# A change to a kernel

A Trainium2 kernel in raw Bass. Each change is traced through the code before it is run; then its result is given, and at the end why.

## The inputs

The reference program's inputs, by name, type and shape:

~~~text
L0_attn_a_x: float32 [4, 2048, 256]
L0_attn_a_W: float32 [256, 256]
L0_attn_a_b: float32 [256]
L0_attn_b_Wq: float32 [1024, 256]
L0_attn_b_bq: float32 [1024]
L0_attn_b_Wk: float32 [1024, 256]
L0_attn_b_bk: float32 [1024]
L0_attn_b_Wv: float32 [1024, 256]
L0_attn_b_bv: float32 [1024]
L0_attn_b_Wo: float32 [256, 1024]
L0_attn_b_bo: float32 [256]
L0_ffn_W_r: float32 [256, 256]
L0_ffn_W_k: float32 [256, 256]
L0_ffn_W_v: float32 [256, 256]
L0_ffn_mu_r: float32 [256]
L0_ffn_mu_k: float32 [256]
~~~

## The kernel

This version passes the check below. Parts that the changes do not touch are left out, as marked.

~~~python
from contextlib import ExitStack
import concourse.bass as bass
import numpy as np
from concourse import mybir
F32 = mybir.dt.float32
F32R = mybir.dt.float32r
F16 = mybir.dt.float16
BF16 = mybir.dt.bfloat16
U32 = mybir.dt.uint32
ALU = mybir.AluOpType
ACT = mybir.ActivationFunctionType
AX = mybir.AxisListType
P = 128
BATCH, SEQ, C = 4, 2048, 256
NBLK = BATCH * SEQ // P
BPB = SEQ // P
CK = C // P
EPS = 1e-5
HEADS, HD = 16, 64
QKV = HEADS * HD
GROUP = 4
NG = HEADS // GROUP
# ... lines 23 to 30 left out
class Need:
    def __init__(self, eng):
        self.eng = eng
    def __call__(self, sem, count):
        if not isinstance(count, int) or count > 0:
            self.eng.wait_ge(sem, count)
def identity(nc, pool, tile, made, n=1):
    nc.gpsimd.memset(tile[:, :], 0.0).then_inc(made, 1)
    pool.wait_ge(made, n)
    nc.gpsimd.affine_select(out=tile[:, :], in_=tile[:, :], compare_op=ALU.not_equal, fill=1.0,
                            base=0, pattern=[[-1, P]], channel_multiplier=1).then_inc(made, 1)
def ffn_constants(nc, stack):
# ... lines 43 to 100 stand in the diff
        valued = sem("valued")
        stats_made = sem("stats_made")
        mv_made = sem("mv_made")
        veps_made = sem("veps_made")
        rstd_made = sem("rstd_made")
# ... lines 106 to 116 stand in the diff
        r_done = sem("r_done")
        gate_made = sem("gate_made")
# ... lines 119 to 124 stand in the diff
            ba = sb("ba", [P, C])
            vb = sb("vb", [P, BATCH, C])
            value_in = sem("value_in")
# ... lines 128 to 296 stand in the diff
            if value is not None:
                for b in range(BATCH):
# ... lines 299 to 360 stand in the diff
            if value is not None:
                act_e.dma_start(wa[:, :, :], value_wt.rearrange("(k p) c -> p k c", p=P)).then_inc(wa_in, 16)
                act_e.dma_start(ba[:, :], value_b.partition_broadcast(P)).then_inc(wa_in, 16)
            if weights is not None:
                wr_t, wk_t, wv_t, mu_r, mu_k = weights
                for w, ap in ((WR, wr_t), (WK, wk_t)):
                    act_e.dma_start(w_raw[:, w, :, :], ap.rearrange("(k p) c -> p k c", p=P)).then_inc(consts, 16)
                act_e.dma_start(mu[:, R, :], mu_r).then_inc(consts, 16)
                act_e.dma_start(mu[:, K, :], mu_k).then_inc(consts, 16)
                act_e.dma_start(w_v[:, :, :], wv_t.rearrange("(k p) c -> p k c", p=P)).then_inc(wv_in, 16)
                act_e.wait_ge(consts, 16 * 4)
                nc.scalar.activation(w_h[:, :, :, :], w_raw[:, :, :, :], ACT.Copy).then_inc(w_high, 1)
            if value is not None:
                act_e.wait_ge(va_t, BATCH)
# ... lines 375 to 447 stand in the diff
                for b in range(BATCH):
                    for k in range(CK):
                        last = nc.tensor.matmul((k_ps, v_ps)[b // 2][:, b % 2, 0:C],
# ... lines 451 to 512 stand in the diff
        def sb(what, shape, dt=F32):
            return held.enter_context(nc.sbuf_tensor(f"pre_{what}", shape, dt))
        def sem(what):
            return sems.enter_context(nc.semaphore(f"pre_{what}"))
        self.nc = nc
        self.sources = (wq_t, wk_t, wv_t, wo_t)
        self.bias_sources = (bq, bk)
        self.raw = sb("raw", [P, 4, CK * QKV])
        self.w_h = sb("w_h", [P, CK, 3 * QKV], F16)
        self.w_l = sb("w_l", [P, CK, 3 * QKV], F16)
        self.wo_h = sb("wo_h", [P, QKV // P, C], F16)
        self.wo_l = sb("wo_l", [P, QKV // P, C], F16)
        self.bias = sb("bias", [P, 2, QKV // P])
# ... lines 526 to 533 left out
        self.spill = nc.dram_tensor("w_max_of_partitions", (P, 4), F32, kind="Internal").ap()
        self.raw_in = sem("raw_in")
        self.w_maxed = sem("w_maxed")
        self.spilled = sem("spilled")
        self.all_in = sem("all_in")
        self.chain = sem("chain")
# ... lines 540 to 556 stand in the diff
    def target(self, n):
        if n == self.ON:
            return (self.wo_h[:, :, :].rearrange("p a c -> p (a c)"), self.wo_l[:, :, :].rearrange("p a c -> p (a c)"),
# ... lines 560 to 579 stand in the diff
                                    ALU.max).then_inc(self.chain, 1)
            dve.wait_ge(self.chain, 2)
            nc.vector.tensor_scalar(w_pow[:, :].bitcast(U32), self.w_top[:, :].bitcast(U32), EXPONENT, None,
                                    ALU.bitwise_and).then_inc(self.chain, 1)
            dve.wait_ge(self.chain, 3)
            nc.vector.tensor_scalar(w_pow[:, 0:2], w_pow[:, 0:2], S_LEAST, 1.0 / W_TOP, ALU.max, ALU.mult)
            nc.vector.tensor_scalar(w_pow[:, 2:3], w_pow[:, 2:3], O_LEAST, 1.0 / W_TOP, ALU.max, ALU.mult)
            nc.vector.tensor_scalar(w_pow[:, 3:4], w_pow[:, 3:4], O_LEAST, 1.0 / O_TOP, ALU.max,
                                    ALU.mult).then_inc(self.chain, 1)
            dve.wait_ge(self.chain, 4)
            nc.vector.reciprocal(w_up[:, :], w_pow[:, :]).then_inc(self.w_upped, 1)
            dve.wait_ge(self.w_upped, 1)
            nc.vector.tensor_scalar(self.bias[:, 0, :], self.bias[:, 0, :], w_up[:, 0:1], None, ALU.mult)
# ... lines 593 to 610 stand in the diff
    SB = 4
    NS = NBLK // SB
    SPB = SEQ // (SB * P)
    STEPS = NS * NG
    WCOLS = QKV // P
    VE = HD + 1
    HI, LO = 0, 1
    TERMS = ((HI, HI), (HI, LO), (LO, HI))
    QC, KC, VC = 0, QKV, 2 * QKV
    SLOTS = NG + 2 * SB
    HB = 4
    def sem(what):
        return sems.enter_context(nc.semaphore(f"at_{what}"))
    with ExitStack() as mem:
        def sb(what, shape, dt=F32):
            return mem.enter_context(nc.sbuf_tensor(f"at_{what}", shape, dt))
# ... lines 627 to 630 left out
        bias = pre.bias
# ... lines 632 to 640 left out
        stats = sb("stats", [P, SB, 6])
        mv = sb("mv", [P, SB, 2])
        veps = sb("veps", [P, SB])
        rstd = sb("rstd", [P, SB])
        shift = sb("shift", [P, SB])
        power = sb("power", [P, SB])
        eps = sb("eps", [P, SB])
        x_halves = sb("x_halves", [P, 2, SB, C], F16)
        xt = sb("xt", [P, 2, 2, SB, CK, P], F16)
# ... lines 650 to 670 left out
        made = sem("made")
# ... lines 672 to 678 left out
        stored = [sem("stored0"), sem("stored1")]
        stats_made = sem("stats_made")
        mv_made = sem("mv_made")
        veps_made = sem("veps_made")
        rstd_made = sem("rstd_made")
        shift_made = sem("shift_made")
        xn_made = sem("xn_made")
# ... lines 686 to 688 left out
        k_done = [sem("k_first_done"), sem("k_second_done")]
        q_done = [sem("q_first_done"), sem("q_second_done")]
        v_done = [sem("v_first_done"), sem("v_second_done")]
# ... lines 692 to 714 left out
        x_made = sem("x_made")
# ... lines 716 to 719 left out
        def step(t):
# ... lines 721 to 732 left out
        def _(sp):
# ... lines 734 to 762 left out
            def load_tables(S):
                if big(S):
# ... lines 765 to 767 left out
                    at = SB * P * (S % SPB)
# ... lines 769 to 774 left out
            def store(i):
                if step(i):
                    sp.wait_ge(x_made, i + 1)
                    sp.dma_start(x_out[:, i, :], x_res[:, i % 2, :]).then_inc(stored[i % 2], 16)
# ... lines 779 to 797 left out
        def _(pool):
# ... lines 799 to 807 left out
            for kind, half, rule in ((0, 1, until), (1, 0, past), (1, 1, until)):
                part = masks[:, kind, half * P:(half + 1) * P]
# ... lines 810 to 846 left out
            def inverse_std(S):
                if big(S):
                    pool.wait_ge(mv_made, 2 * (S + 1))
                    need(xn_made, S)
                    nc.gpsimd.tensor_tensor(veps[:, :], mv[:, :, 1], eps[:, :], ALU.add).then_inc(veps_made, 1)
                    pool.wait_ge(veps_made, S + 1)
                    nc.gpsimd.tensor_tensor(rstd[:, :], veps[:, :], power[:, :], ALU.pow).then_inc(rstd_made, 1)
# ... lines 854 to 933 left out
            def moments(S, part):
                if big(S):
                    dve.wait_ge(ln_in, 16 * (S + 1))
                    for blk in (2 * part, 2 * part + 1):
                        last = nc.vector.bn_stats(stats[:, blk, :], x_ln[:, blk, :])
                    last.then_inc(stats_made, 1)
                    dve.wait_ge(stats_made, 2 * S + part + 1)
                    need(rstd_made, S)
                    for blk in (2 * part, 2 * part + 1):
                        last = nc.vector.bn_aggr(mv[:, blk, :], stats[:, blk, :])
                    last.then_inc(mv_made, 1)
            def shift_of(S):
                if big(S):
                    dve.wait_ge(rstd_made, S + 1)
                    need(xn_made, S)
                    nc.vector.scalar_tensor_tensor(shift[:, :], mv[:, :, 0], -1.0, rstd[:, :], ALU.mult,
                                                   ALU.mult).then_inc(shift_made, 1)
# ... lines 951 to 1075 left out
            def normalize(S):
                if big(S):
                    act.wait_ge(shift_made, S + 1)
                    for blk in range(SB):
                        last = nc.scalar.activation(x_ln[:, blk, :], x_ln[:, blk, :], ACT.Identity,
                                                    bias=shift[:, blk:blk + 1], scale=rstd[:, blk:blk + 1])
                    last.then_inc(xn_made, 1)
# ... lines 1083 to 1142 left out
            def keys_of(t, half):
                if step(t):
                    r = t // NG % 2
                    pe.wait_ge(xt_in[r], xt_ready(t // NG))
                    need(v_low[half], t)
                    project(r, KC + t % NG * 2 * P, half, k_done[half])
# ... lines 1149 to 1226 left out
        tiles = ffn_constants(nc, sems)
# ... lines 1228 to 1267 left out
~~~

## The check

Each version is built for the chip and then run in the instruction-level simulator with its race detector on. The run must end, and the outputs must be finite and agree with the reference within bounds. A version can fail by a data race, a semaphore race, a deadlock, NaN or inf, wrong values, a read of memory that it has not written, or a refusal by the build. The simulator fills memory that was never written with NaN and refuses most reads of bytes that still belong to an earlier tile. The race detector takes semaphore waits and drains, with what follows from them, as order. Queue order serves between TensorE's matmuls and transposes, except in the row-tile case below; on another engine it does not order a compute instruction's write after an earlier compute instruction's read, whatever the distance. It also counts as data races, when nothing orders them, two engines on one PSUM bank and 32-partition quadrant, reads included; two matmuls from different row tiles of one tiling mode into one bank and quadrant; and two Pool instructions in which different Q7 cores both read or both write the same 16 partitions, the cores being counted from each operand's start partition. A wait on an engine's compute instruction covers its earlier compute instructions. Most reads of SBUF or PSUM bytes last written under another tensor's name are refused, padding included.

## Change 1, to the kernel above

~~~diff
--- before.py
+++ after.py
@@ -43,58 +43,61 @@
     def sb(what, shape, dt=F32):
         return stack.enter_context(nc.sbuf_tensor(f"ffn_{what}", shape, dt))
     return (sb("w_h", [P, 2, CK, C], F32R), sb("w_l", [P, 2, CK, C], F32R), sb("w_v", [P, CK, C]),
-            sb("mu", [P, 2, CK]), sb("ident", [P, P]))
+            sb("mu", [P, 2, CK]), sb("mu_rest", [P, 2, CK]), sb("ident", [P, P]))
 def ffn_phase(nc, sems, name, x_in, x_out, tiles, weights=None, value=None, side=None):
     CB = 4
     N = CB * P
     CHUNKS = NBLK // CB
     CPB = CHUNKS // BATCH
-    SLOTS = 4
+    SLOTS = 6
+    AHEAD = 4
     R, K = 0, 1
     HIGH, LOW = 0, 1
     TERMS = ((HIGH, HIGH), (LOW, HIGH), (HIGH, LOW))
+    RUN = range(-AHEAD, CHUNKS + 1)
+    BEHIND_NTH = {(K, 1): 0, (R, 1): 1, (R, 0): 2, (K, 0): 3}
+    BEHIND_LAST = (3, 1)
+    MIX_NTH = {(K, 1): 0, (R, 1): 1, (K, 0): 2, (R, 0): 3}
+    MATRIX_NTH = {K: 0, R: 1}
     def sem(what):
         return sems.enter_context(nc.semaphore(f"{name}_{what}"))
+    def done(c, nth=0, of=1):
+        return of * c + nth + 1
+    def last_first(c, h):
+        return done(c, 1 - h, 2)
+    def real(c):
+        return 0 <= c < CHUNKS
     with ExitStack() as mem:
         def sb(what, shape, dt=F32):
             return mem.enter_context(nc.sbuf_tensor(f"{name}_{what}", shape, dt))
         def bank(what):
             return mem.enter_context(nc.psum_tensor(f"{name}_{what}", [P, 2, 512], F32))
-        if value is not None:
-            x_raw = sb("x_raw", [P, 2, CB, C])
         x = sb("x", [P, SLOTS, CB, C])
-        x_new = sb("x_new", [P, 2, CB, C])
-        xn = sb("xn", [P, CB, C])
-        stats = sb("stats", [P, CB, 6])
-        mv = sb("mv", [P, CB, 2])
-        veps = sb("veps", [P, CB])
-        rstd = sb("rstd", [P, CB])
-        shift = sb("shift", [P, CB])
+        xn = sb("xn", [P, 2, CB, C])
+        stats = sb("stats", [P, 2, CB, 6])
+        mv = sb("mv", [P, 2, CB, 2])
+        veps = sb("veps", [P, 2, CB])
+        rstd = sb("rstd", [P, 2, CB])
+        shift = sb("shift", [P, 2, CB])
         power = sb("power", [P, CB])
         eps = sb("eps", [P, CB])
-        carrier = sb("carrier", [P, 1])
-        xt = sb("xt", [P, 2, CK, N + 1])
-        zero = sb("zero", [P, CK, 1])
-        step = sb("step", [P, CK, N])
+        zero = sb("zero", [P, 2, CK, 1])
+        behind = sb("behind", [P, 2, CK, 2 * N + 1])
         mix = sb("mix", [P, 2, CK, N])
-        mix_h = sb("mix_h", [P, 2, CK, N], F32R)
-        mix_l = sb("mix_l", [P, 2, CK, N], F32R)
+        mix_h = sb("mix_h", [P, 2, 2, CK, N], F32R)
+        mix_l = sb("mix_l", [P, 2, 2, CK, N], F32R)
         relu = sb("relu", [P, CK, N])
         act = sb("act", [P, 2, CK, N])
-        gate = sb("gate", [P, 2, 2 * C])
-        gated = sb("gated", [P, 2, 2 * C])
-        if weights is not None:
-            w_raw = sb("w_raw", [P, 2, CK, C])
-        w_h, w_l, w_v, mu, ident = tiles
+        gate = sb("gate", [P, 2, 2, 2 * C])
+        gated = sb("gated", [P, 2, 2, 2 * C])
+        w_h, w_l, w_v, mu, mu_rest, ident = tiles
         WR, WK = range(2)
         t_ps = bank("t_ps")
         k_ps = bank("k_ps")
         r_ps = bank("r_ps")
         v_ps = bank("v_ps")
-        load = [sem(f"load{s}") for s in range(2 if value is not None else SLOTS)]
-        stored = [sem(f"stored{s}") for s in range(2)]
-        consts = sem("consts")
-        ident_made = sem("ident_made")
+        moved = [sem(f"x{s}_moved") for s in range(SLOTS)]
+        ready = sem("ready")
         wv_in = sem("wv_in")
         w_high = sem("w_high")
         w_low = sem("w_low")
@@ -106,11 +109,11 @@
         shift_made = sem("shift_made")
         xn_made = sem("xn_made")
         t_done = sem("t_done")
-        xt_made = sem("xt_made")
-        step_made = sem("step_made")
+        edge_made = sem("edge_made")
+        behind_made = sem("behind_made")
         mix_made = sem("mix_made")
-        mixh_made = sem("mixh_made")
-        mixl_made = sem("mixl_made")
+        high_made = sem("high_made")
+        low_made = sem("low_made")
         k_done = sem("k_done")
         relu_made = sem("relu_made")
         act_made = sem("act_made")
@@ -119,6 +122,11 @@
         v_done = sem("v_done")
         gated_made = sem("gated_made")
         x_made = sem("x_made")
+        READY = 3 if weights is None else 5
+        if weights is not None:
+            w_raw = sb("w_raw", [P, 2, CK, C])
+            consts = sem("consts")
+            rest_made = sem("rest_made")
         if value is not None:
             value_wt, value_b = value
             wa = sb("wa", [P, CK, C])
@@ -128,169 +136,94 @@
             wa_in = sem("wa_in")
             va_stats = sem("va_stats")
             va_mv = sem("va_mv")
+            va_veps = sem("va_veps")
             va_rstd = sem("va_rstd")
             va_xn = sem("va_xn")
             va_t = sem("va_t")
             va_xt = sem("va_xt")
             va_done = sem("va_done")
             vb_made = sem("vb_made")
-            value_now = sb("value_now", [P, C])
-            value_now_made = sem("value_now_made")
+        def loads(c):
+            return 32 * (c // SLOTS) + 16
+        def stores(c):
+            return 32 * (c // SLOTS) + 32
         def chunk(ap, c):
-            return ap[:, bass.ts(c, CB), :]
+            return ap[:, c * CB:(c + 1) * CB, :]
+        def halved(tile, c, h):
+            return tile[:, c % SLOTS, 2 * h:2 * h + 2, :].rearrange("p a c -> p (a c)")
         block = mem.enter_context(nc.Block())
-        def over_batches(body):
-            def run(eng):
-                body(eng, 0)
-                with eng.Fori(1, BATCH - 1) as b:
-                    body(eng, b)
-                body(eng, BATCH - 1)
-            return run
-        def before(b, s):
-            return not isinstance(b, int) or b * CPB + s > 0
-        def remain(b, s, ahead):
-            return not isinstance(b, int) or b * CPB + s + ahead < CHUNKS
         @block.sync
         def _(sp):
             need = Need(sp)
             if value is not None:
-                for b in range(BATCH):
-                    sp.dma_start(xn[:, b, :], x_in[1, b * BPB, :].partition_broadcast(P)).then_inc(value_in, 16)
-            def fetch(c, s):
-                if value is None:
-                    sp.dma_start(x[:, s, :, :], chunk(x_in, c)).then_inc(load[s], 16)
-                else:
-                    sp.dma_start(x_raw[:, s % 2, :, :], chunk(x_in, c)).then_inc(load[s % 2], 16)
-            for s in range(SLOTS if value is None else 2):
-                fetch(s, s)
-            if value is not None:
-                for s in range(2, 4):
-                    sp.wait_ge(valued, s - 1)
-                    fetch(s, s)
-            if side is not None:
-                side.sync_load(sp)
-            def store(c, s):
-                sp.dma_start(chunk(x_out, c), x_new[:, s % 2, :, :]).then_inc(stored[s % 2], 16)
-            def batch(sp, b):
-                for s in range(CPB):
-                    c = b * CPB + s
-                    if before(b, s):
-                        sp.wait_ge(x_made, c)
-                        store(c - 1, s + 1)
-                    if value is not None and remain(b, s, 4):
-                        sp.wait_ge(valued, c + 3)
-                        fetch(c + 4, s)
-                    if value is None and before(b, s) and remain(b, s, 3):
-                        fetch(c + 3, (s + 3) % SLOTS)
-                    if side is not None and isinstance(b, int):
-                        side.sync(sp, b, s)
-            over_batches(batch)(sp)
-            sp.wait_ge(x_made, CHUNKS)
-            store(CHUNKS - 1, 1)
-            for s in range(2):
-                sp.wait_ge(stored[s], 16 * CHUNKS // 2)
+                sp.dma_start(xn[:, 0, :, :], x_in[1, 0:NBLK:BPB, :].partition_broadcast(P)).then_inc(value_in, 16)
+            def fetch(c):
+                if real(c):
+                    need(moved[c % SLOTS], stores(c - SLOTS))
+                    sp.dma_start(x[:, c % SLOTS, :, :], chunk(x_in, c)).then_inc(moved[c % SLOTS], 16)
+            def store(c):
+                if real(c):
+                    sp.wait_ge(x_made, last_first(c, 0))
+                    sp.dma_start(chunk(x_out, c), x[:, c % SLOTS, :, :]).then_inc(moved[c % SLOTS], 16)
+            for c in RUN:
+                store(c - 1)
+                fetch(c + AHEAD)
+                if side is not None:
+                    side.sync(sp, c)
+            for c in range(CHUNKS - SLOTS, CHUNKS):
+                sp.wait_ge(moved[c % SLOTS], stores(c))
         @block.gpsimd
         def _(pool):
             need = Need(pool)
-            nc.gpsimd.memset(power[:, :], -0.5).then_inc(ident_made, 1)
-            nc.gpsimd.memset(eps[:, :], EPS)
-            nc.gpsimd.memset(zero[:, :, :], 0.0).then_inc(ident_made, 1)
+            nc.gpsimd.memset(power[:, :], -0.5).then_inc(ready, 1)
+            nc.gpsimd.memset(eps[:, :], EPS).then_inc(ready, 1)
+            nc.gpsimd.memset(zero[:, :, :, :], 0.0).then_inc(ready, 1)
             if weights is not None:
-                identity(nc, pool, ident, ident_made, 3)
-            pool.wait_ge(ident_made, 2)
-            def inverse_std(n, made):
-                nc.gpsimd.tensor_tensor(veps[:, :], mv[:, :, 1], eps[:, :], ALU.add).then_inc(veps_made, 1)
-                pool.wait_ge(veps_made, n)
-                nc.gpsimd.tensor_tensor(rstd[:, :], veps[:, :], power[:, :], ALU.pow).then_inc(made, 1)
-            first = 1 if value is not None else 0
+                identity(nc, pool, ident, ready, 4)
+            pool.wait_ge(ready, 3)
             if value is not None:
                 pool.wait_ge(va_mv, 1)
-                inverse_std(1, va_rstd)
-            def next_value(b):
-                if value is not None:
-                    nc.gpsimd.tensor_copy(value_now[:, :], vb[:, b, :]).then_inc(value_now_made, 1)
-            def take(b, slot, loads):
-                if value is None:
-                    return
-                pool.wait_ge(load[slot % 2], 16 * loads)
-                pool.wait_ge(value_now_made, b + 1)
-                row = value_now[:, :].unsqueeze(1).broadcast_to([P, CB, C])
-                nc.gpsimd.tensor_tensor(x[:, slot, :, :], x_raw[:, slot % 2, :, :], row,
-                                        ALU.add).then_inc(valued, 1)
+                nc.gpsimd.tensor_tensor(veps[:, 1, :], mv[:, 1, :, 1], eps[:, :], ALU.add).then_inc(va_veps, 1)
+                pool.wait_ge(va_veps, 1)
+                nc.gpsimd.tensor_tensor(rstd[:, 1, :], veps[:, 1, :], power[:, :], ALU.pow).then_inc(va_rstd, 1)
             def std_of(c):
-                pool.wait_ge(mv_made, c + 1)
-                need(xn_made, c)
-                inverse_std(c + 1 + first, rstd_made)
-            def step_of(c, s):
-                pool.wait_ge(xt_made, c + 1)
-                need(mix_made, 2 * c)
-                for k in range(CK):
-                    nc.gpsimd.tensor_tensor(step[:, k, :], xt[:, s % 2, k, 1:N + 1], xt[:, s % 2, k, 0:N],
-                                            ALU.subtract).then_inc(step_made, 1)
-            if value is not None:
-                pool.wait_ge(vb_made, 1)
-            next_value(0)
-            take(0, 0, 1)
-            std_of(0)
-            take(0, 1, 1)
-            step_of(0, 0)
-            std_of(1)
-            take(0, 2, 2)
-            def add_gated(c, s):
-                need(stored[s % 2], 16 * (c // 2) if isinstance(c, int) else 8 * (c - s % 2))
-                for h in range(2):
-                    pool.wait_ge(gated_made, 2 * c + h + 1)
-                    flat = lambda tile: tile.rearrange("p (h a) c -> p h (a c)", h=2)[:, h]
-                    last = nc.gpsimd.tensor_tensor(flat(x_new[:, s % 2, :, :]), flat(x[:, s % SLOTS, :, :]),
-                                                   gated[:, h, :], ALU.add)
-                last.then_inc(x_made, 1)
-            def batch(pool, b):
-                for s in range(CPB):
-                    c = b * CPB + s
-                    if remain(b, s, 1):
-                        step_of(c + 1, s + 1)
-                    if remain(b, s, 2):
-                        std_of(c + 2)
-                    if remain(b, s, 3) and s == 1 and value is not None:
-                        pool.wait_ge(valued, CPB * (b + 1))
-                    if before(b, s):
-                        add_gated(c - 1, (s + SLOTS - 1) % SLOTS)
-                    if remain(b, s, 3):
-                        ahead = b + (s + 3) // CPB
-                        if s == 1 and value is not None:
-                            next_value(ahead)
-                        if value is not None:
-                            need(x_made, c)
-                        take(ahead, (s + 3) % SLOTS, 2 * ahead + (s + 3) % CPB // 2 + 1)
-            over_batches(batch)(pool)
-            add_gated(CHUNKS - 1, SLOTS - 1)
+                if real(c):
+                    pool.wait_ge(mv_made, c + 1)
+                    need(xn_made, 2 * (c - 1))
+                    nc.gpsimd.tensor_tensor(veps[:, c % 2, :], mv[:, c % 2, :, 1], eps[:, :],
+                                            ALU.add).then_inc(veps_made, 1)
+                    pool.wait_ge(veps_made, c + 1)
+                    nc.gpsimd.tensor_tensor(rstd[:, c % 2, :], veps[:, c % 2, :], power[:, :],
+                                            ALU.pow).then_inc(rstd_made, 1)
+            def add_gated(c, h):
+                if real(c):
+                    pool.wait_ge(gated_made, last_first(c, h))
+                    nc.gpsimd.tensor_tensor(halved(x, c, h), halved(x, c, h), gated[:, c % 2, h, :],
+                                            ALU.add).then_inc(x_made, 1)
+            for c in RUN:
+                std_of(c + 3)
+                add_gated(c, 1)
+                add_gated(c, 0)
         @block.vector
         def _(dve):
             need = Need(dve)
-            def moments(src, n, made):
+            if value is not None:
+                dve.wait_ge(value_in, 16)
                 for j in range(CB):
-                    last = nc.vector.bn_stats(stats[:, j, :], src[:, j, :])
-                last.then_inc(stats_made, 1)
-                dve.wait_ge(stats_made, n)
-                nc.vector.memset(carrier[:, :], 0.0)
+                    last = nc.vector.bn_stats(stats[:, 1, j, :], xn[:, 0, j, :])
+                last.then_inc(va_stats, 1)
+                dve.wait_ge(va_stats, 1)
                 for j in range(CB):
-                    last = nc.vector.bn_aggr(mv[:, j, :], stats[:, j, :])
-                last.then_inc(made, 1)
-            def shift_of(n):
-                dve.wait_ge(rstd_made, n + 1)
-                nc.vector.scalar_tensor_tensor(shift[:, :], mv[:, :, 0], -1.0, rstd[:, :], ALU.mult,
-                                               ALU.mult).then_inc(shift_made, 1)
-            first = 1 if value is not None else 0
-            if value is not None:
-                dve.wait_ge(value_in, 16 * BATCH)
-                moments(xn, 1, va_mv)
+                    last = nc.vector.bn_aggr(mv[:, 1, j, :], stats[:, 1, j, :])
+                last.then_inc(va_mv, 1)
                 dve.wait_ge(va_rstd, 1)
                 for j in range(CB):
-                    last = nc.vector.tensor_scalar(xn[:, j, :], xn[:, j, :], mv[:, j, 0:1], rstd[:, j:j + 1],
-                                                   ALU.subtract, ALU.mult)
+                    last = nc.vector.tensor_scalar(xn[:, 0, j, :], xn[:, 0, j, :], mv[:, 1, j, 0:1],
+                                                   rstd[:, 1, j:j + 1], ALU.subtract, ALU.mult)
                 last.then_inc(va_xn, 1)
             if weights is not None:
                 dve.wait_ge(consts, 16 * 4)
+                nc.vector.tensor_scalar(mu_rest[:, :, :], mu[:, :, :], -1.0, 1.0, ALU.mult, ALU.add).then_inc(rest_made, 1)
                 dve.wait_ge(w_high, 1)
                 nc.vector.tensor_tensor(w_l[:, :, :, :], w_raw[:, :, :, :], w_h[:, :, :, :].bitcast(F32),
                                         ALU.subtract).then_inc(w_low, 1)
@@ -299,62 +232,72 @@
                     dve.wait_ge(va_done, b + 1)
                     nc.vector.tensor_tensor(vb[:, b, :], (k_ps, v_ps)[b // 2][:, b % 2, 0:C],
                                             ba[:, :], ALU.add).then_inc(vb_made, 1)
-            def moments_of(c, slot, loads):
-                if value is None:
-                    dve.wait_ge(load[slot], 16 * loads)
-                else:
-                    dve.wait_ge(valued, c + 1)
-                need(shift_made, c)
-                moments(x[:, slot, :, :], c + 1 + first, mv_made)
-            def mix_of(c, s):
-                need(mixh_made, 2 * c)
-                need(mixl_made, 2 * c)
-                for k in range(CK):
-                    dve.wait_ge(step_made, CK * c + k + 1)
-                    for m in (K, R):
-                        last = nc.vector.scalar_tensor_tensor(
-                            mix[:, m, k, :], step[:, k, :], mu[:, m, k:k + 1], xt[:, s % 2, k, 0:N],
-                            ALU.mult, ALU.add)
-                        if k == CK - 1:
-                            last.then_inc(mix_made, 1)
-            def mix_low(c, n):
-                m = (K, R)[n]
-                dve.wait_ge(mixh_made, 2 * c + n + 1)
-                need((k_done, r_done)[n], 2 * c)
-                nc.vector.tensor_tensor(mix_l[:, m, :, :], mix[:, m, :, :], mix_h[:, m, :, :].bitcast(F32),
-                                        ALU.subtract).then_inc(mixl_made, 1)
-            moments_of(0, 0, 1)
-            shift_of(0)
-            moments_of(1, 1, 1)
-            mix_of(0, 0)
-            shift_of(1)
-            mix_low(0, 0)
-            mix_low(0, 1)
-            def gate_value(c):
-                need(x_made, c)
-                for h in range(2):
-                    dve.wait_ge(gate_made, 2 * c + h + 1)
-                    dve.wait_ge(v_done, 2 * c + h + 1)
-                    nc.vector.tensor_tensor(gated[:, h, :], v_ps[:, h, :], gate[:, h, :],
+            def take(c):
+                if value is not None and real(c):
+                    dve.wait_ge(moved[c % SLOTS], loads(c))
+                    dve.wait_ge(vb_made, c // CPB + 1)
+                    row = vb[:, c // CPB, :].unsqueeze(1).broadcast_to([P, CB, C])
+                    nc.vector.tensor_tensor(x[:, c % SLOTS, :, :], x[:, c % SLOTS, :, :], row,
+                                            ALU.add).then_inc(valued, 1)
+            def moments(c):
+                if real(c):
+                    if value is not None:
+                        dve.wait_ge(valued, c + 1)
+                    else:
+                        dve.wait_ge(moved[c % SLOTS], loads(c))
+                    need(shift_made, c - 1)
+                    for j in range(CB):
+                        last = nc.vector.bn_stats(stats[:, c % 2, j, :], x[:, c % SLOTS, j, :])
+                    last.then_inc(stats_made, 1)
+                    dve.wait_ge(stats_made, c + 1)
+                    need(rstd_made, c - 1)
+                    for j in range(CB):
+                        last = nc.vector.bn_aggr(mv[:, c % 2, j, :], stats[:, c % 2, j, :])
+                    last.then_inc(mv_made, 1)
+            def shift_of(c):
+                if real(c):
+                    dve.wait_ge(rstd_made, c + 1)
+                    need(xn_made, 2 * (c - 1))
+                    nc.vector.scalar_tensor_tensor(shift[:, c % 2, :], mv[:, c % 2, :, 0], -1.0, rstd[:, c % 2, :],
+                                                   ALU.mult, ALU.mult).then_inc(shift_made, 1)
+            def mixed(c, m, k):
+                if real(c):
+                    dve.wait_ge(behind_made, done(c, BEHIND_LAST[k], 4))
+                    dve.wait_ge(edge_made, c // 2 + 1)
+                    need(high_made, done(c - 1, MATRIX_NTH[m], 2))
+                    need(low_made, done(c - 1, MATRIX_NTH[m], 2))
+                    at = c % 2 * N
+                    nc.vector.scalar_tensor_tensor(mix[:, m, k, :], t_ps[:, k, :], mu[:, m, k:k + 1],
+                                                   behind[:, m, k, at:at + N], ALU.mult,
+                                                   ALU.add).then_inc(mix_made, 1)
+            def low_of(c, m):
+                if real(c):
+                    dve.wait_ge(high_made, done(c, MATRIX_NTH[m], 2))
+                    need((r_done, k_done)[m], done(c - 2, 1, 2))
+                    nc.vector.tensor_tensor(mix_l[:, c % 2, m, :, :], mix[:, m, :, :],
+                                            mix_h[:, c % 2, m, :, :].bitcast(F32),
+                                            ALU.subtract).then_inc(low_made, 1)
+            def gate_value(c, h):
+                if real(c):
+                    dve.wait_ge(gate_made, last_first(c, h))
+                    dve.wait_ge(v_done, last_first(c, h))
+                    need(x_made, last_first(c - 2, h))
+                    nc.vector.tensor_tensor(gated[:, c % 2, h, :], v_ps[:, h, :], gate[:, c % 2, h, :],
                                             ALU.mult).then_inc(gated_made, 1)
-            def batch(dve, b):
-                for s in range(CPB):
-                    c = b * CPB + s
-                    if remain(b, s, 2):
-                        moments_of(c + 2, (s + 2) % SLOTS, b + (s + 2) // CPB + 1)
-                    if remain(b, s, 1):
-                        mix_of(c + 1, s + 1)
-                    if before(b, s):
-                        gate_value(c - 1)
-                    if remain(b, s, 2):
-                        shift_of(c + 2)
-                    if remain(b, s, 1):
-                        mix_low(c + 1, 0)
-                        mix_low(c + 1, 1)
-                    if side is not None and isinstance(b, int):
-                        side.vector(dve, b, s)
-            over_batches(batch)(dve)
-            gate_value(CHUNKS - 1)
+            for c in RUN:
+                mixed(c + 1, K, 0)
+                mixed(c + 1, R, 0)
+                shift_of(c + 2)
+                take(c + 3)
+                low_of(c + 1, K)
+                low_of(c + 1, R)
+                moments(c + 3)
+                gate_value(c, 1)
+                mixed(c + 2, K, 1)
+                mixed(c + 2, R, 1)
+                gate_value(c, 0)
+                if side is not None:
+                    side.vector(dve, c)
         @block.scalar
         def _(act_e):
             need = Need(act_e)
@@ -375,73 +318,87 @@
                 for b in range(BATCH):
                     nc.scalar.activation(mix[:, b // 2, :, (b % 2) * P:(b % 2 + 1) * P],
                                          t_ps[:, :, b * P:(b + 1) * P], ACT.Copy).then_inc(va_xt, 1)
-            def transposed(c, s):
-                act_e.wait_ge(t_done, c + 1)
-                need(mix_made, 2 * (c - 1))
-                if s % CPB == 0:
-                    before = zero[:, :, :]
-                    act_e.wait_ge(ident_made, 2)
-                else:
-                    before = xt[:, (s - 1) % 2, :, N:N + 1]
-                    need(xt_made, c)
-                nc.scalar.activation(xt[:, s % 2, :, 0:1], before, ACT.Copy)
-                nc.scalar.activation(xt[:, s % 2, :, 1:N + 1], t_ps[:, :, :], ACT.Copy).then_inc(xt_made, 1)
-            def mix_high(c, n):
-                m = (K, R)[n]
-                act_e.wait_ge(mix_made, 2 * c + n + 1)
-                need((k_done, r_done)[n], 2 * c)
-                nc.scalar.activation(mix_h[:, m, :, :], mix[:, m, :, :], ACT.Copy).then_inc(mixh_made, 1)
-            def normalize(c, slot):
-                act_e.wait_ge(shift_made, c + 1)
-                need(t_done, c)
-                for j in range(CB):
-                    last = nc.scalar.activation(xn[:, j, :], x[:, slot, j, :], ACT.Identity,
-                                                bias=shift[:, j:j + 1], scale=rstd[:, j:j + 1])
-                last.then_inc(xn_made, 1)
-            normalize(0, 0)
-            transposed(0, 0)
-            normalize(1, 1)
-            mix_high(0, 0)
-            mix_high(0, 1)
-            def batch(act_e, b):
-                for s in range(CPB):
-                    c = b * CPB + s
-                    if remain(b, s, 1):
-                        transposed(c + 1, s + 1)
-                    for m in range(CK):
-                        act_e.wait_ge(k_done, CK * c + m + 1)
-                        need(act_made, CK * (c - 1) + m + 1)
-                        nc.scalar.activation(relu[:, m, :], k_ps[:, m, :], ACT.Relu).then_inc(relu_made, 1)
-                    for m in range(CK):
-                        act_e.wait_ge(relu_made, CK * c + m + 1)
-                        if not isinstance(b, int) or c > 1:
-                            act_e.wait_ge(v_done, 2 * (c - 1))
-                        nc.scalar.activation(act[:, s % 2, m, :], relu[:, m, :], ACT.Square).then_inc(act_made, 1)
-                    if remain(b, s, 1):
-                        mix_high(c + 1, 0)
-                    if remain(b, s, 2):
-                        normalize(c + 2, (s + 2) % SLOTS)
-                    if remain(b, s, 1):
-                        mix_high(c + 1, 1)
-                    for h in range(2):
-                        act_e.wait_ge(r_done, 2 * c + h + 1)
-                        need(gated_made, 2 * (c - 1) + h + 1)
-                        nc.scalar.activation(gate[:, h, :], r_ps[:, h, :], ACT.Sigmoid).then_inc(gate_made, 1)
-                    if side is not None and isinstance(b, int):
-                        side.scalar(act_e, b, s)
-            over_batches(batch)(act_e)
+            if weights is not None:
+                act_e.wait_ge(rest_made, 1)
+            def edge(c):
+                if real(c) and c % 2 == 0:
+                    need(mix_made, done(c - 2, 3, 4))
+                    if c % CPB == 0:
+                        act_e.wait_ge(ready, 3)
+                        nc.scalar.activation(behind[:, :, :, 0:1], zero[:, :, :, :], ACT.Copy).then_inc(edge_made, 1)
+                    else:
+                        act_e.wait_ge(behind_made, done(c - 1, 3, 4))
+                        nc.scalar.activation(behind[:, :, :, 0:1], behind[:, :, :, 2 * N:2 * N + 1],
+                                             ACT.Copy).then_inc(edge_made, 1)
+            def behind_of(c, m, k):
+                if real(c):
+                    act_e.wait_ge(t_done, last_first(c, k))
+                    need(mix_made, done(c - 2, MIX_NTH[m, k], 4))
+                    if c % 2 == 1:
+                        act_e.wait_ge(edge_made, c // 2 + 1)
+                    at = c % 2 * N + 1
+                    nc.scalar.activation(behind[:, m, k, at:at + N], t_ps[:, k, :], ACT.Copy,
+                                         scale=mu_rest[:, m, k:k + 1]).then_inc(behind_made, 1)
+            def high_of(c, m):
+                if real(c):
+                    act_e.wait_ge(mix_made, done(c, MIX_NTH[m, 0], 4))
+                    need((r_done, k_done)[m], done(c - 2, 1, 2))
+                    nc.scalar.activation(mix_h[:, c % 2, m, :, :], mix[:, m, :, :], ACT.Copy).then_inc(high_made, 1)
+            def normalize(c, part):
+                if real(c):
+                    act_e.wait_ge(shift_made, c + 1)
+                    need(t_done, last_first(c - 2, 0))
+                    if value is not None and c == 0:
+                        act_e.wait_ge(va_t, BATCH)
+                    for j in (2 * part, 2 * part + 1):
+                        last = nc.scalar.activation(xn[:, c % 2, j, :], x[:, c % SLOTS, j, :], ACT.Identity,
+                                                    bias=shift[:, c % 2, j:j + 1], scale=rstd[:, c % 2, j:j + 1])
+                    last.then_inc(xn_made, 1)
+            def relu_of(c, m):
+                if real(c):
+                    act_e.wait_ge(k_done, done(c, m, 2))
+                    need(act_made, last_first(c - 1, m))
+                    nc.scalar.activation(relu[:, m, :], k_ps[:, m, :], ACT.Relu).then_inc(relu_made, 1)
+            def square_of(c, m):
+                if real(c):
+                    act_e.wait_ge(relu_made, done(c, m, 2))
+                    need(v_done, last_first(c - 2, 0))
+                    nc.scalar.activation(act[:, c % 2, m, :], relu[:, m, :], ACT.Square).then_inc(act_made, 1)
+            def sigmoid_of(c, h):
+                if real(c):
+                    act_e.wait_ge(r_done, last_first(c, h))
+                    need(gated_made, last_first(c - 2, h))
+                    nc.scalar.activation(gate[:, c % 2, h, :], r_ps[:, h, :], ACT.Sigmoid).then_inc(gate_made, 1)
+            for c in RUN:
+                relu_of(c, 0)
+                edge(c + 1)
+                behind_of(c + 1, K, 1)
+                behind_of(c + 1, R, 1)
+                relu_of(c, 1)
+                behind_of(c + 1, R, 0)
+                square_of(c, 1)
+                behind_of(c + 1, K, 0)
+                square_of(c, 0)
+                high_of(c + 1, K)
+                high_of(c + 1, R)
+                normalize(c + 2, 1)
+                sigmoid_of(c, 1)
+                normalize(c + 2, 0)
+                sigmoid_of(c, 0)
+                if side is not None:
+                    side.scalar(act_e, c)
         @block.tensor
         def _(pe):
             need = Need(pe)
             w_parts = (w_h, w_l)
             if weights is not None:
-                pe.wait_ge(ident_made, 4)
+                pe.wait_ge(ready, READY)
             if value is not None:
                 pe.wait_ge(va_xn, 1)
                 for b in range(BATCH):
                     for k in range(CK):
                         last = nc.tensor.transpose(t_ps[:, k, b * P:(b + 1) * P],
-                                                   xn[:, b, k * P:(k + 1) * P], ident[:, :])
+                                                   xn[:, 0, b, k * P:(k + 1) * P], ident[:, :])
                     last.then_inc(va_t, 1)
                 pe.wait_ge(va_xt, BATCH)
                 pe.wait_ge(wa_in, 32)
@@ -451,62 +408,62 @@
                                                 mix[:, b // 2, k, (b % 2) * P:(b % 2 + 1) * P], wa[:, k, :],
                                                 start=k == 0, stop=k == CK - 1)
                     last.then_inc(va_done, 1)
-            def transposes(c):
-                pe.wait_ge(xn_made, c + 1)
-                need(xt_made, c)
-                for k in range(CK):
+            def transposes(c, k):
+                if real(c):
+                    pe.wait_ge(xn_made, 2 * (c + 1))
+                    need(mix_made, done(c - 1, MIX_NTH[R, k], 4))
                     for j in range(CB):
                         last = nc.tensor.transpose(t_ps[:, k, j * P:(j + 1) * P],
-                                                   xn[:, j, k * P:(k + 1) * P], ident[:, :])
-                last.then_inc(t_done, 1)
-            transposes(0)
-            if weights is not None:
-                pe.wait_ge(w_low, 1)
-            def values(c, slot):
-                pe.wait_ge(act_made, CK * (c + 1))
-                if weights is not None and isinstance(c, int) and c == 0:
-                    pe.wait_ge(wv_in, 16)
-                for h in range(2):
-                    need(gated_made, 2 * (c - 1) + h + 1)
-                    if value is not None and isinstance(c, int) and c == 0:
+                                                   xn[:, c % 2, j, k * P:(k + 1) * P], ident[:, :])
+                    last.then_inc(t_done, 1)
+            def keys_of(c, m):
+                if real(c):
+                    pe.wait_ge(low_made, done(c, MATRIX_NTH[K], 2))
+                    need(relu_made, done(c - 1, m, 2))
+                    if weights is not None and c == 0:
+                        pe.wait_ge(w_low, 1)
                         pe.wait_ge(vb_made, BATCH)
+                    for n, (wp, xp) in enumerate(TERMS):
+                        for k in range(CK):
+                            last = nc.tensor.matmul(
+                                k_ps[:, m, :], w_parts[wp][:, WK, k, m * P:(m + 1) * P],
+                                (mix_h, mix_l)[xp][:, c % 2, K, k, :],
+                                start=n == 0 and k == 0, stop=n == 2 and k == CK - 1)
+                    last.then_inc(k_done, 1)
+            def receptance(c, h):
+                if real(c):
+                    pe.wait_ge(low_made, done(c, MATRIX_NTH[R], 2))
+                    need(gate_made, last_first(c - 1, h))
+                    for j in range(2):
+                        t = (2 * h + j) * P
+                        for n, (wp, xp) in enumerate(TERMS):
+                            for k in range(CK):
+                                last = nc.tensor.matmul(
+                                    r_ps[:, h, j * C:(j + 1) * C],
+                                    (mix_h, mix_l)[xp][:, c % 2, R, k, t:t + P], w_parts[wp][:, WR, k, :],
+                                    start=n == 0 and k == 0, stop=n == 2 and k == CK - 1)
+                    last.then_inc(r_done, 1)
+            def values(c, h):
+                if real(c):
+                    pe.wait_ge(act_made, last_first(c, 0))
+                    need(gated_made, last_first(c - 1, h))
+                    if weights is not None and c == 0:
+                        pe.wait_ge(wv_in, 16)
                     for j in range(2):
                         t = (2 * h + j) * P
                         for k in range(CK):
-                            last = nc.tensor.matmul(v_ps[:, h, j * C:(j + 1) * C], act[:, slot, k, t:t + P],
+                            last = nc.tensor.matmul(v_ps[:, h, j * C:(j + 1) * C], act[:, c % 2, k, t:t + P],
                                                     w_v[:, k, :], start=k == 0, stop=k == CK - 1)
                     last.then_inc(v_done, 1)
-            def batch(pe, b):
-                for s in range(CPB):
-                    c = b * CPB + s
-                    if remain(b, s, 1):
-                        transposes(c + 1)
-                    pe.wait_ge(mixl_made, 2 * c + 1)
-                    for m in range(CK):
-                        need(relu_made, CK * (c - 1) + m + 1)
-                        for n, (wp, xp) in enumerate(TERMS):
-                            for k in range(CK):
-                                last = nc.tensor.matmul(
-                                    k_ps[:, m, :], w_parts[wp][:, WK, k, m * P:(m + 1) * P],
-                                    (mix_h, mix_l)[xp][:, K, k, :],
-                                    start=n == 0 and k == 0, stop=n == 2 and k == CK - 1)
-                        last.then_inc(k_done, 1)
-                    if before(b, s):
-                        values(c - 1, (s + 1) % 2)
-                    pe.wait_ge(mixl_made, 2 * c + 2)
-                    for h in range(2):
-                        need(gate_made, 2 * (c - 1) + h + 1)
-                        for j in range(2):
-                            t = (2 * h + j) * P
-                            for n, (wp, xp) in enumerate(TERMS):
-                                for k in range(CK):
-                                    last = nc.tensor.matmul(
-                                        r_ps[:, h, j * C:(j + 1) * C],
-                                        (mix_h, mix_l)[xp][:, R, k, t:t + P], w_parts[wp][:, WR, k, :],
-                                        start=n == 0 and k == 0, stop=n == 2 and k == CK - 1)
-                        last.then_inc(r_done, 1)
-            over_batches(batch)(pe)
-            values(CHUNKS - 1, (CHUNKS - 1) % 2)
+            for c in RUN:
+                keys_of(c, 0)
+                keys_of(c, 1)
+                transposes(c + 1, 0)
+                receptance(c, 1)
+                receptance(c, 0)
+                transposes(c + 2, 1)
+                values(c, 1)
+                values(c, 0)
 class Prepared:
     QN, KN, VN, ON = range(4)
     def __init__(self, nc, sems, held, wq_t, wk_t, wv_t, wo_t, bq, bk):
@@ -540,17 +497,19 @@
         self.w_upped = sem("w_upped")
         self.w_high = sem("w_high")
         self.w_low = sem("w_low")
-    def sync_load(self, sp):
-        for n, ap in enumerate(self.sources):
-            sp.dma_start(self.raw[:, n, :].rearrange("p (k c) -> p k c", k=ap.shape[0] // P),
-                         ap.rearrange("(k p) c -> p k c", p=P)).then_inc(self.raw_in, 16)
-        for n, ap in enumerate(self.bias_sources):
-            sp.dma_start(self.bias[:, n, :], ap).then_inc(self.raw_in, 16)
-    def sync(self, sp, b, s):
-        if b == 0 and s == 3:
+    SPILL_AT, SCALE_AT = 3, 5
+    CAST_AT = (6, 8, 10, 12)
+    def sync(self, sp, c):
+        if c == 0:
+            for n, ap in enumerate(self.sources):
+                sp.dma_start(self.raw[:, n, :].rearrange("p (k c) -> p k c", k=ap.shape[0] // P),
+                             ap.rearrange("(k p) c -> p k c", p=P)).then_inc(self.raw_in, 16)
+            for n, ap in enumerate(self.bias_sources):
+                sp.dma_start(self.bias[:, n, :], ap).then_inc(self.raw_in, 16)
+        if c == self.SPILL_AT:
             sp.wait_ge(self.w_maxed, 1)
             sp.dma_start(self.spill, self.w_max[:, :]).then_inc(self.spilled, 16)
-        if b == BATCH - 1 and s == 0:
+        if c == self.SPILL_AT + 1:
             sp.wait_ge(self.spilled, 16)
             sp.dma_start(self.w_all[:, :], self.spill.rearrange("p n -> (p n)").partition_broadcast(P))\
                 .then_inc(self.all_in, 16)
@@ -560,20 +519,20 @@
                     self.raw[:, n, :])
         cols = slice(n * QKV, (n + 1) * QKV)
         return (self.w_h[:, :, cols], self.w_l[:, :, cols], self.raw[:, n, :].rearrange("p (k c) -> p k c", k=CK))
-    def vector(self, dve, b, s):
+    def vector(self, dve, c):
         nc = self.nc
-        if b == 0 and s in (1, 2):
+        if c in (1, 2):
             dve.wait_ge(self.raw_in, 16 * 6)
-            for n in (2 * s - 2, 2 * s - 1):
+            for n in (2 * c - 2, 2 * c - 1):
                 nc.vector.tensor_reduce(self.w_max[:, n:n + 1], self.raw[:, n, :], AX.X, ALU.max,
                                         apply_absolute_value=True)
-        if b == 0 and s == 3:
+        if c == 2:
             nc.vector.tensor_reduce(self.b_max[:, :], self.bias[:, :, :], AX.X, ALU.max,
                                     apply_absolute_value=True).then_inc(self.chain, 1)
             dve.wait_ge(self.chain, 1)
             nc.vector.scalar_tensor_tensor(self.w_max[:, 0:2], self.b_max[:, :], BIAS_SHARE, self.w_max[:, 0:2],
                                            ALU.mult, ALU.max).then_inc(self.w_maxed, 1)
-        if b == BATCH - 1 and s == 0:
+        if c == self.SCALE_AT:
             w_pow, w_up = self.w_pow, self.w_up
             dve.wait_ge(self.all_in, 16)
             nc.vector.tensor_reduce(self.w_top[:, :], self.w_all[:, :].rearrange("p (q n) -> p n q", n=4), AX.X,
@@ -593,18 +552,18 @@
             nc.vector.tensor_scalar(self.bias[:, 1, :], self.bias[:, 1, :], w_up[:, 1:2], None, ALU.mult)
             nc.vector.scalar_tensor_tensor(self.s_scale[:, :], w_pow[:, 0:1], -SCALE, w_pow[:, 1:2], ALU.mult, ALU.mult)
             nc.vector.tensor_tensor(self.o_down[:, :], w_pow[:, 2:3], w_pow[:, 3:4], ALU.mult)
-        if b == BATCH - 1:
-            for n in ((), (0,), (1,), (2, 3))[s]:
-                high, low, raw = self.target(n)
-                dve.wait_ge(self.w_high, n + 1)
-                nc.vector.scalar_tensor_tensor(low, raw, w_up_of(self, n), high, ALU.mult,
-                                               ALU.subtract).then_inc(self.w_low, 1)
-    def scalar(self, act, b, s):
-        if b == BATCH - 1:
-            for n in ((0,), (1,), (2,), (3,))[s]:
-                high, low, raw = self.target(n)
-                act.wait_ge(self.w_upped, 1)
-                self.nc.scalar.activation(high, raw, ACT.Copy, scale=w_up_of(self, n)).then_inc(self.w_high, 1)
+        if c - 1 in self.CAST_AT:
+            n = self.CAST_AT.index(c - 1)
+            high, low, raw = self.target(n)
+            dve.wait_ge(self.w_high, n + 1)
+            nc.vector.scalar_tensor_tensor(low, raw, w_up_of(self, n), high, ALU.mult,
+                                           ALU.subtract).then_inc(self.w_low, 1)
+    def scalar(self, act, c):
+        if c in self.CAST_AT:
+            n = self.CAST_AT.index(c)
+            high, low, raw = self.target(n)
+            act.wait_ge(self.w_upped, 1)
+            self.nc.scalar.activation(high, raw, ACT.Copy, scale=w_up_of(self, n)).then_inc(self.w_high, 1)
 def w_up_of(prepared, n):
     return prepared.w_up[:, n:n + 1]
 def attention_phase(nc, sems, x_in, x_out, pre, bv, bo, cos, sin):
~~~

### Trace

**Step 1. Hunks.**
- Constants: `mu_rest` joins the tiles. SLOTS is 6, AHEAD 4, RUN is range(-4, 17) because CHUNKS = 64/4 = 16. The helpers `done`, `last_first` and `real` are new.
- Buffers: `x_raw`, `x_new`, `xt`, `step`, `carrier` and `value_now` go, and `behind` comes. `xn`, stats to shift, `mix_h/l`, `gate` and `gated` gain a slot index of 2.
- Semaphores: `moved[6]` replaces load and stored, `ready` replaces `ident_made`, and `edge_made`, `behind_made`, `high_made`, `low_made`, `rest_made` and `va_veps` are new.
- sync: unrolled, loads and stores share `x`. Pool: std and an in-place gated add. Vector: take, moments, mix and low parts. Scalar: edge, behind, high, normalize. Tensor: transposes split by k, order of h reversed.
- Prepared: `side` is driven by c, with SPILL_AT 3, SCALE_AT 5 and CAST_AT 6, 8, 10, 12.

**Step 2. Space.** In bytes per partition: x 24576, xn 8192, small tiles 384, zero 16, behind 16400, mix 8192, mix_h and mix_l 32768, relu 4096, act 8192, gate and gated 16384, w_raw 4096, wa/ba/vb 7168, shared tiles 10784. The sum is 141248. Prepared's printed tensors add 32768 + 24576 + 8192 + 64, giving 206848. Its remaining tiles are declared in unprinted lines. Uses such as `"p (q n) -> p n q", n=4` put `w_all` near 2048 and the others at a few words each, so about 209 thousand plus padding. The Trainium skill's SBUF page gives about 208 KiB usable, 212992. It fits on these lines, with under 4 KiB spare; other held tensors are not shown. PSUM stays at four two-bank tensors, 8 banks.

**Step 3. `x` slots.** Chunk 6 reuses slot 0: `need(moved[...], stores(0))` waits 32, that is, load 0 plus store 0. Chunk 12 waits 64. Chunks 0 to 5 get a count of 0 and skip. `store(c)` waits x_made 2c+2, both halves. Does the in-place Pool add race with ACT's read of `x`? It waits `gated_made`, which follows `gate_made` from `sigmoid_of(c)`, after `normalize(c)` on ACT. The last waits are 64 for chunks 10 and 11 and 96 for 12 to 15, matching the increments. Increments on one `moved` are serialized by x_made and the stores wait, so no wait has two possible fillers.

**Step 4. Value prologue.** It uses slot 1 of the statistics and xn slot 0. `moments(1)` rewrites `stats[:, 1]` after DVE waited `va_rstd`, which follows `va_mv`. `mv[:, 1]` is rewritten after `va_done`, which follows `va_xn`. Pool's `rstd[:, 1]` rewrite waits `mv_made` 2, behind all of that. `normalize(0)` waits `va_t` BATCH before overwriting `xn[:, 0]`. `mixed(0)` overwrites mix after `va_done` 4. `keys_of(0)` waits `vb_made` BATCH before reusing k_ps, and v_ps comes later on PE. That line requires value with weights; the call is not printed.

**Step 5. `ready`.** Three memsets give 3, the identity memset 4 (`n=4`), affine_select 5, and READY is 5. `rest_made` orders `mu_rest` before ACT uses it as scale.

**Step 6. Counts of the new semaphores.** On ACT the behind order is (K,1), (R,1), (R,0), (K,0): 0, 1, 2, 3, as in BEHIND_NTH. BEHIND_LAST gives 3 for k=0 and 1 for k=1, each the second of its pair. On DVE iteration c issues (c+1,K,0), (c+1,R,0), then (c+2,K,1), (c+2,R,1), so each chunk sees k=1 first and MIX_NTH is 0, 1, 2, 3. Transposes likewise: k=1 an iteration ahead, then k=0, agreeing with `last_first(c, k)`. Squares, sigmoids, values and adds run 1 then 0; relu and keys run 0 then 1 with `done(c, m, 2)`.

**Step 7. t_ps.** ACT and DVE both read bank k, and the PSUM page counts reads against reads as collisions. `mixed` waits for both behind copies of that k, so the reads are ordered. The next transposes into k wait `mix_made` for (R,k), which covers (K,k) and both copies.

**Step 8. `behind`.** The tile holds 2N+1 = 1025 columns. Even c writes 1 to 512 and reads 0 to 511; odd c writes 513 to 1024 and reads 512 to 1023. Column 512 is also read by `mixed(c-1)` when even c rewrites it, yet `behind_of` needs only mix of c-2. Does anything close that? `behind_of` also waits `t_done` of (c,k), whose transpose waited mix of (c-1,R,k). Closed transitively. Column 1024 is read by `edge(c-1)`; odd c waits `edge_made` c//2+1, which covers it. Edge's own write of column 0 needs mix of c-2. At c = 0, 4, 8, 12 edge uses zero; otherwise it copies column 1024. Values: t·mu + prev·(1−mu), equal to the old formula.

**Step 9. Remaining reuse.** `mix` waits high and low of c-1. `mix_h/l` wait k_done or r_done of c-2, index R=0 to `r_done`. `act` waits v_done of c-2, `gate` gated_made, `gated` x_made. `stats` waits shift_made c-1; `mv` also rstd_made c-1; `veps`, `rstd` and `shift` wait xn_made 2(c-1), two increments per chunk. DVE's own writes after reads are covered by these chains.

**Step 10. Deadlock.** DVE in iteration c blocks at `mixed(c+2,K,1)` on ACT iteration c+1. ACT there passes `relu_of(c+1,0)`, needing PE's keys of c+1, which need `low_of(c+1,K)`, already issued by DVE, and PE's `values(c,0)`, needing `gate_value(c-1,0)`, an iteration older. `transposes(c+2,1)` needs `normalize(c+2)`, with its shift early in DVE iteration c. Start: DVE at -2 waits behind 2, given by ACT at -1 after `transposes(0,1)`. Both close. Pool's `std_of(c+3)` waits moments that precede `gate_value(c,1)`.

**Step 11. Side.** DVE at c=1 waits the SP loads of c=0; w_maxed at 2, spill at 3, gather at 4, scale at 5, casts at 6, 8, 10, 12 with low parts one later. Each waits on an earlier iteration, the gather on SP's own spill and the others on another engine.

**Step 12. Legality.** `scalar_tensor_tensor` takes one PSUM input; the others are in SBUF. Pool touches only SBUF. `0:NBLK:BPB` gives 4 rows, matching xn's [4, 256].

**Step 13. Weighing.** No printed line opens a fault. The riskiest access is the rewrite of column 512 of `behind`, closed by the mix wait in `transposes`; the residual risk is SBUF space and the unprinted calls. The forecast is a pass.

Verdict before the run: it passes the check (chance of passing: 83 in 100).

### Result

The version passed the check. It also gave the right result on a Trainium2 chip.

## Why change 1 passed

A near version failed with a data race:

~~~text
PsumBankConflict: PSUM bank conflict (core 0): DVE READ(f1_t_ps) and the earlier Activation READ(f1_t_ps) both use PSUM bank 1, partitions 0-31, and nothing orders them: the earlier instruction is Activation instruction #19 and engine DVE is only synchronized with Activation instructions through #18.
Prior Instruction I-1185 : ACT Activation wait:S[f1_t_done]>=1 out=[dt.float32@f1_behind_set+1026:[[4100, 128], [1, 512]]] in=[dt.float32@f1_t_ps_set+512:[[1024, 128], [1, 512]], 0, dt.float32@ffn_mu_rest_set+1:[[4, 128], [1, 1]], 0] func=ActivationFunctionType.Copy  update:S[f1_behind_made]++1
[cut]
~~~

From that version to this one:

~~~diff
--- before.py
+++ after.py
@@ -57,4 +57,5 @@
     RUN = range(-AHEAD, CHUNKS + 1)
     BEHIND_NTH = {(K, 1): 0, (R, 1): 1, (R, 0): 2, (K, 0): 3}
+    BEHIND_LAST = (3, 1)
     MIX_NTH = {(K, 1): 0, (R, 1): 1, (K, 0): 2, (R, 0): 3}
     MATRIX_NTH = {K: 0, R: 1}
@@ -262,5 +263,5 @@
             def mixed(c, m, k):
                 if real(c):
-                    dve.wait_ge(behind_made, done(c, BEHIND_NTH[m, k], 4))
+                    dve.wait_ge(behind_made, done(c, BEHIND_LAST[k], 4))
                     dve.wait_ge(edge_made, c // 2 + 1)
                     need(high_made, done(c - 1, MATRIX_NTH[m], 2))
~~~

The place where this rewrite could most easily break is PSUM tensor `t_ps`. ScalarE now copies bank k twice in `behind_of`, scaled by `mu_rest` for K and for R, while VectorE reads the same bank directly in `mixed`. For k=1 the copies are issued (K,1), then (R,1).

`dve.wait_ge(behind_made, done(c, BEHIND_LAST[k], 4))` with `BEHIND_LAST = (3, 1)` makes VectorE wait for the second copy of its bank: count 2 for chunk 0, k=1, and 4 for k=0.

The near version waited on `BEHIND_NTH[m, k]`, so `mixed(0, K, 1)` started at count 1. The message shows this: VectorE was ordered only through Activation #18, and #19 reads `t_ps` at element 512, bank 1. Its output offset 1026 and `mu_rest` offset 1 are m=R, k=1.

The rule comes from the message, the stated check and the PSUM page: two engines on one bank and quadrant collide, reads included. In the other direction, the next transposes into bank k wait on `mix_made` for (R,k), which follows both copies.

The trace in hindsight. The forecast was right. Step 7 decided it: "`mixed` waits for both behind copies of that k, so the reads are ordered", with step 6 supplying the issue order and the positions 3 and 1, which `done` turns into counts 4 and 2 for chunk 0. Recounted: the printed tiles come to 141248 and, with Prepared's printed ones, 206848; chunk 0, k=1 waits for 2; the final `moved` waits are 64 and 96. Step 2 estimated Prepared's unprinted tiles and step 4 rested on an unprinted call; the accepted build and the clean run settle both, as they do the doubts over column 512 of `behind` and the start-up order.

To carry over. When a change lets a second engine read a PSUM bank that another engine reads several times, check that the wait covers the other engine's last read of that bank, not only the one that produced the needed data.
